# A change to a kernel

A Trainium2 kernel in Tile. Each change is traced through the code before it is run; then its result is given, and at the end why.

## The inputs

From the reference program:

~~~python
kernel_name = 'mk_hybrid_d1_jaxref_r8_64bb93'
~~~

The reference program's inputs, by name, type and shape:

~~~text
L0_attn_a_x: float32 [8, 512, 128]
L0_attn_a_Wq: float32 [128, 128]
L0_attn_a_Wk: float32 [128, 128]
L0_attn_a_Wv: float32 [128, 128]
L0_attn_a_Wb: float32 [16, 128]
L0_attn_a_Wo: float32 [128, 128]
L0_attn_a_conv_q: float32 [128, 4]
L0_attn_a_conv_k: float32 [128, 4]
L0_attn_a_conv_v: float32 [128, 4]
L0_attn_a_o_norm_w: float32 [8]
L0_attn_b_Wq: float32 [128, 128]
L0_attn_b_Wk: float32 [128, 128]
L0_attn_b_Wv: float32 [128, 128]
L0_attn_b_Wo: float32 [128, 128]
L0_attn_b_bo: float32 [128]
L0_ffn_Wg: float32 [128, 8]
L0_ffn_W1: float32 [8, 128, 256]
L0_ffn_W2: float32 [8, 256, 128]
~~~

## The kernel

This version passes the check below. Parts that the changes do not touch are left out, as marked.

~~~python
import math
import re
from contextlib import ExitStack
import concourse.bass as bass
import concourse.tile as tile
from concourse import mybir
from concourse.masks import make_identity
from concourse._compat import with_exitstack
F32 = mybir.dt.float32
BF16 = mybir.dt.bfloat16
I32 = mybir.dt.int32
AF = mybir.ActivationFunctionType
ALU = mybir.AluOpType
AX = mybir.AxisListType
PSUM = bass.MemoryType.PSUM
DRAM = bass.MemoryType.DRAM
P = 128
NH = 16
HD = 8
NB = 8
CH = 64
HB = 4
NE = 8
NF = 256
NBK = 15
V1 = HD + 1
TK = 4
SUB = 4
LANES = 4
LEAD = 4
WTS = 4
GENERAL = 5
SETS = 3
AHEAD = 8
BUSY = 0.7
SUMS_ON_POOL = ()
PREPARED_ON_POOL = ()
VALUES_ON_POOL = ()
ADDED_ON_PE = ()
AHEAD_OF = 0.0
PLANS = 4
FAVOURED = {}
DENSE = ('g6', 'f7', 'g7')
BIG = float(1 << 30)
LN_EPS = 1e-5
ATT_A_EPS = 1e-6
ATT_B_EPS = 1e-5
TABLES = ("exp", "silu", "sqrt")
TABLE_OF = {AF.Exp: "exp", AF.Tanh: "exp", AF.Silu: "silu", AF.Sqrt: "sqrt"}
class Event:
    at = None
    causes = ()
class Stream:
    def __init__(self, state, key, part, steps):
        self.state, self.key, self.part, self.steps = state, key, part, steps
        self.on = None
        self.done = self.spawned = 0
class Weaver:
    def __init__(self, chains, favoured):
        self.chains, self.favoured = chains, favoured
        self.clock = {}
        self.table = None
        self.stream = Stream(None, (), None, None)
        self.now, self.on, self.lag = 0.0, None, 0.0
        self.since, self.causes = 0.0, []
        self.live = []
        self.steps = []
        self.waiting = None
    def took(self, engine, us, lag=0.1, table=None, lands=0.0):
        start = max(self.clock.get(engine, 0.0), self.now if engine == self.on else self.seen())
        if table and table != self.table:
            self.table = table
            start += 1.3
        self.clock[engine] = start + us
        self.steps.append((engine, us, table, self.waited(engine), (self.stream.key, self.stream.done)))
        self.stream.done += 1
        self.now, self.on, self.lag = start + us + lands, engine, lag
        self.since, self.causes = self.now, [(len(self.steps) - 1, lands, lag, engine)]
    def waited(self, engine=None):
        moved = self.now - self.since
        return [(i, us + moved + (0.0 if on == engine else lag)) for i, us, lag, on in self.causes]
    def seen(self):
        return self.now + self.lag
    def goes_on(self, at):
        if at > self.seen():
            self.now, self.on, self.lag = at, None, 0.0
    def joins(self, at, causes):
# ... lines 88 to 94 left out
        for i, us, lag, on in self.causes + [(i, us, 0.0, None) for i, us in causes]:
# ... lines 96 to 98 left out
        self.since = self.now
    def state(self):
        return self.now, self.on, self.lag, self.since, self.causes
    def spawn(self, steps, part=None):
        ended = Event()
        def run():
            yield from steps
            ended.at, ended.causes = self.seen(), self.waited()
        of = self.stream
        self.live.append(Stream(self.state(), (of.key, of.spawned), part or of.part, run()))
        of.spawned += 1
        return ended
    def run(self):
        def start(s):
            at, was_on, lag = s.state[:3]
            if isinstance(s.on, Event):
                return max(at + lag, s.on.at)
            engine = "ACT" if s.on in TABLES else s.on
            at = max(at + (lag if was_on != engine else 0.0), self.clock.get(engine, 0.0))
            return at + (1.3 if s.on in TABLES and s.on != self.table else 0.0)
        def order(s):
            behind = self.chains.get((s.key, s.done), 0.0) + self.favoured.get(s.part, 0)
            return -behind, starts[s]
        while self.live:
# ... lines 123 to 126 left out
            one = min((s for s in able if starts[s] <= soon), key=order)
            if one.on == "PE" and self.waiting:
                self.waiting(starts[one] - self.clock.get("PE", 0.0))
            self.stream = one
# ... lines 131 to 140 left out
    def behind(self):
        length = [step[1] for step in self.steps]
        for n in range(len(length) - 1, -1, -1):
            for i, us in self.steps[n][3]:
                length[i] = max(length[i], self.steps[i][1] + us + length[n])
        return {step[4]: us for step, us in zip(self.steps, length)}
class Slots:
    def __init__(self, weaver, pool, shape, key, n, held=None):
        self.weaver, self.pool, self.shape, self.key, self.held = weaver, pool, shape, key, held
        self.free = [(0.0, i) for i in range(n)]
        self.freed = Event()
        self.causes = {i: () for i in range(n)}
        self.taken = {}
    def take(self, name):
        while not self.free:
            yield self.freed
        at, i = min(self.free)
        self.free.remove((at, i))
        self.weaver.joins(at, self.causes[i])
        if self.held:
            t = self.held[i]
        else:
            t = self.pool.tile(self.shape, F32, tag=f"{self.key}{i}", name=f"{self.key}_{name}")
        self.taken[id(t)] = t, i
        return t
    def give(self, t):
        _, i = self.taken.pop(id(t))
        self.free.append((self.weaver.seen(), i))
        self.causes[i] = self.freed.causes = self.weaver.waited()
        self.freed.at = self.weaver.seen()
        self.freed = Event()
class Shape:
    def __init__(self, shape):
        self.shape = tuple(shape)
    def __getitem__(self, index):
        index = index if isinstance(index, tuple) else (index,)
        kept = [
            len(range(*i.indices(n))) if isinstance(i, slice) else 1
            for i, n in zip(index, self.shape) if not isinstance(i, int)
        ]
        return Shape(kept + list(self.shape[len(index) :]))
    def rearrange(self, pattern, **sizes):
        old, new = (
            [part.strip("()").split() for part in re.findall(r"\(.*?\)|\w+", side)]
            for side in pattern.split("->")
        )
        for parts, n in zip(old, self.shape):
            known = math.prod(sizes[p] for p in parts if p in sizes)
            sizes.update({p: n // known for p in parts if p not in sizes})
        return Shape(math.prod(sizes[p] for p in parts) for parts in new)
    def unsqueeze(self, at):
        return Shape(self.shape[:at] + (1,) + self.shape[at:])
    def to_broadcast(self, shape):
        return Shape(shape)
class Quiet:
    def tile(self, shape, *args, **kw):
        return Shape(shape)
    def value_load(self, *args, **kw):
        return 0
    def __getattr__(self, name):
        return self
    def __call__(self, *args, **kw):
        return self
    def __enter__(self):
        return self
    def __exit__(self, *args):
        pass
class Timed:
    def __init__(self, weaver, engine, key):
        self.weaver, self.engine, self.key = weaver, engine, key
    def __getattr__(self, op):
        call = getattr(self.engine, op)
        def issue(*args, **kw):
            r = call(*args, **kw)
            self.weaver.took(*duration(self.key, op, args, kw))
            return r
        return issue
def free_size(ap):
    n = 1
    for d in ap.shape[1:]:
        n *= d
    return n
# ... lines 223 to 250 left out
def kernel_body(ctx: ExitStack, tc: tile.TileContext, *tensors: bass.AP):
    chains = {}
    for i in range(PLANS):
        weaver = Weaver(chains, {})
        with ExitStack() as nothing:
            merged(nothing, Quiet(), weaver, *(Shape(t.shape) for t in tensors))
        chains = {
            step: us if i == 0 else (us + chains.get(step, us)) / 2
            for step, us in weaver.behind().items()
        }
    merged(ctx, tc, Weaver(chains, FAVOURED), *tensors)
# ... lines 262 to 277 left out
):
    nc = tc.nc
    B, T, D = x.shape
    NCH = T // CH
    ND = NH * HD
    const = ctx.enter_context(tc.tile_pool(name="const", bufs=1))
    dram = ctx.enter_context(tc.tile_pool(name="dram", bufs=2, space=DRAM))
    xp = ctx.enter_context(tc.tile_pool(name="xp", bufs=LEAD + 2))
    work = ctx.enter_context(tc.tile_pool(name="work", bufs=1))
    small = ctx.enter_context(tc.tile_pool(name="small", bufs=1))
    pair = ctx.enter_context(tc.tile_pool(name="pair", bufs=2))
    slots = ctx.enter_context(tc.tile_pool(name="slots", bufs=1))
    ps = ctx.enter_context(tc.tile_pool(name="ps", bufs=1, space=PSUM))
    factors = ps.tile([P, 2, 2, SUB, TK, HD], F32, name="factors")
# ... lines 292 to 297 left out
    ones = const.tile([P, P], BF16, name="ones")
    nc.vector.memset(ones, 1.0)
    wa = const.tile([P, 3 * D + NH], F32, name="wa")
    nc.sync.dma_start(wa, a_wT)
    cw = const.tile([P, 3, 4], F32, name="cw")
    nc.scalar.dma_start(cw, a_conv)
    woa = const.tile([P, D], F32, name="woa")
    nc.scalar.dma_start(woa, a_woT)
    onw = const.tile([P, 1], F32, name="onw")
    nc.scalar.dma_start(onw, a_onorm)
    wg = const.tile([P, NE + 1], F32, name="wg")
    nc.scalar.dma_start(wg[:, 0:NE], f_wg)
    nc.vector.memset(wg[:, NE:], -(float(D) ** -1.5))
    w12 = dram.tile([NE, P, 2 * NF], F32, name="w12", bufs=1)
    wb = const.tile([P, 3 * D], F32, name="wb")
    wob = const.tile([P, D], F32, name="wob")
    bob = const.tile([1, D], F32, name="bob")
    ones1 = const.tile([1, P], F32, name="ones1")
    nc.vector.memset(ones1, 1.0)
    ident = const.tile([P, P], F32, name="ident")
    make_identity(nc, ident)
    centre = const.tile([P, P], F32, name="centre")
    nc.vector.tensor_scalar(centre, ident, 1.0 / D, None, ALU.subtract)
    squares = const.tile([P, D], BF16, name="squares")
    nc.vector.tensor_scalar(woa, woa, onw, None, ALU.mult)
    tri = const.tile([P, P], F32, name="tri")
# ... lines 324 to 328 left out
    hmask = const.tile([P, ND + NH], F32, name="hmask")
# ... lines 330 to 340 left out
    rank = const.tile([P, HB, NE], F32, name="rank")
    for e in range(NE):
        nc.vector.memset(rank[:, :, e : e + 1], float(NE - e))
    earlier = const.tile([P, P], BF16, name="earlier")
    below = const.tile([P, NE + 1, NE], F32, name="below")
    first = const.tile([1, NBK, NE - 1], F32, name="first")
    helds = [const.tile([P, HB + 1, NE], BF16, name=f"held_{i}") for i in range(SETS)]
    rows_by_expert = [
        [dram.tile([NBK * P, D], F32, name=f"{way}_{i}", bufs=1) for way in ("there", "back")]
        for i in range(SETS)
    ]
    def by_row(at):
        return None if isinstance(at, Shape) else bass.IndirectOffsetOnAxis(ap=at, axis=0)
    def blocks(rows):
        return rows.rearrange("(i p) d -> p i d", p=P)
    mhalf = const.tile([P, HB], F32, name="mhalf")
    nc.gpsimd.memset(mhalf, -0.5)
    wc = const.tile([P, 3, 4, D], F32, name="wc")
    late = const.tile([P, NB, 3], F32, name="late")
    nc.gpsimd.memset(late, 0.0)
    sbd = const.tile([P, NB, ND + NH], F32, name="sbd")
    v1s = [const.tile([P, ND + NH], F32, name=f"v1_{i}") for i in range(3)]
    for i in range(3):
        nc.gpsimd.memset(v1s[i][:, ND:], 1.0)
    def held_in(n, shape, key, pool_=slots):
        return Slots(weaver, pool_, shape, key, n)
    banks = held_in(GENERAL, [P, 512], "s", ps)
    long_banks = held_in(7 - GENERAL, [P, 512], "y", ps)
    ys = held_in(4, [P, NB, CH], "y")
    sts = held_in(2, [P, SUB + 1, TK + 1, HD, HD], "st")
    pjs = held_in(2, [P, SUB, TK, HD, V1], "pj")
    pos = held_in(2, [P, 2, SUB, HD, HD], "po")
    mns = held_in(2, [P, 2 * D], "mn")
    phs = held_in(3, [P, 2 * D], "ph")
    vs = Slots(weaver, None, None, "v", 3, v1s)
    kvs = held_in(2, [P, NH, HD, HD], "kv")
    qss = held_in(1, [P, (NH + 2) * HD * HD], "qs")
    qTs = held_in(2, [P, P], "qT")
    nds = held_in(2, [P, ND + NH], "nd")
    dns = held_in(2, [P, NH], "dn")
    xsTs = held_in(3, [P, HB * P], "xsT")
    hTs = held_in(3, [P, HB * P], "hT")
    ybs = held_in(2, [P, HB, D], "yb")
    xns = held_in(LANES + 1, [P, HB, D], "xn")
    ms = [held_in(3, [P, HB, D], f"m{i}") for i in range(SETS)]
    wts = held_in(SETS * WTS, [P, 2 * NF], "wt")
    ahead = [Slots(weaver, None, None, "ahead", AHEAD, list(range(AHEAD))) for _ in range(SETS)]
    sets = Slots(weaver, None, None, "set", SETS, list(range(SETS)))
    def loading_later_weights():
        for w, by in ((wb, b_wT), (wob, b_woT), (bob, b_bo)):
            yield "SP"
            sp.dma_start(w, by)
        fire("wb")
        zero = yield from ms[0].take("zero")
        yield "POOL"
        pool.memset(zero, 0.0)
        yield "POOL"
        pool.memset(earlier, 1.0)
        nc.gpsimd.affine_select(
            out=earlier, in_=earlier, compare_op=ALU.is_gt, fill=0.0, base=0, pattern=[[1, P]],
            channel_multiplier=-1,
        )
        nc.gpsimd.memset(below, 0.0)
        for e in range(1, NE + 1):
            nc.gpsimd.memset(below[:, e, 0:e], 1.0)
        for i in range(NBK):
            nc.gpsimd.memset(first[:, i, :], float(P * i))
        for held in helds:
            nc.gpsimd.memset(held[:, HB, :], 0.0)
        for half in range(2):
            es = slice(half * NE // 2, (half + 1) * NE // 2)
            for to, by in [(slice(0, NF), f_w1[es])] + [
                (slice(NF + f * D, NF + (f + 1) * D), f_w2[es, f * P : (f + 1) * P, :])
                for f in range(2)
            ]:
                yield "SP"
                sp.dma_start(w12[es, :, to], by)
                weaver.took("SP", 1.5)
        for xd, _ in rows_by_expert:
            for g in range(0, NBK, 4):
                n = min(4, NBK - g)
                yield "SP"
                sp.dma_start(blocks(xd)[:, g : g + n, :], zero[:, 0:n, :])
                weaver.now -= 2.6
        weaver.now += 2.6
        ms[0].give(zero)
# ... lines 427 to 445 left out
    def centred(w, n, name):
        pt = yield from banks.take(f"cw_{name}")
        yield "PE"
        pe.matmul(pt[:, 0:n], centre, w, start=True, stop=True)
        yield "ACT"
        act.copy(w, pt[:, 0:n])
        banks.give(pt)
    xts = {}
    done = {}
    def fired(*key):
        return done.setdefault(key, Event())
    def fire(*key):
        fired(*key).at, fired(*key).causes = weaver.seen(), weaver.waited()
    def all_of(events):
        for e in events:
            yield e
    def layer_norm(xt, name, tag):
        st = small.tile([P, HB, 6], F32, tag="st" + tag, name=f"st_{name}")
        mv = small.tile([P, HB, 2], F32, tag="mv" + tag, name=f"mv_{name}")
# ... lines 465 to 468 left out
        rs = small.tile([P, 2, HB], F32, tag="rs" + tag, name=f"rs_{name}")
# ... lines 470 to 475 left out
        xn = work.tile([P, HB, D], F32, tag="xn" + tag, name=f"xn_{name}")
# ... lines 477 to 483 left out
    def inverse_deviation(xt, mean, name, tag):
        ss = small.tile([P, HB], F32, tag="ss" + tag, name=f"ss_{name}")
# ... lines 486 to 491 left out
        rs = small.tile([P, HB], F32, tag="rs" + tag, name=f"rs_{name}")
# ... lines 493 to 497 left out
    def transposed(src, dst, name, n=HB):
        pt = yield from banks.take(f"pt_{name}")
        yield "PE"
        for j in range(n):
            pe.transpose(pt[:, j * P : (j + 1) * P], src[:, j, :], ident)
        yield "ACT"
        act.copy(dst[:, 0 : n * P], pt[:, 0 : n * P])
        banks.give(pt)
    def in_units(dram, c, i):
        return dram[:, c * CH : (c + 1) * CH, :].rearrange("(j i) t d -> i t j d", i=2)[i]
    NS = CH // TK
    ready = {}
    resident = []
    def prepare(c):
        n = f"a{c}"
        scr = dram.tile([3, NB, NH * HD, CH], F32, tag="scr", name=f"scr_{c}")
        scb = dram.tile([NB, NH, CH], F32, tag="scb", name=f"scb_{c}")
        xt = xp.tile([P, HB, D], F32, tag="x", name=f"x_{n}")
# ... lines 516 to 520 left out
        xnT = work.tile([P, NB, CH + 3], F32, tag="xnTa", name=f"xnT_{n}")
# ... lines 522 to 525 left out
        yield "ACT"
        act.copy(xnT[:, :, 0:3], late)
        act.copy(xnT[:, :, 3:], pt.rearrange("p (b t) -> p b t", b=NB))
        banks.give(pt)
        if c + 1 < NCH:
            yield "ACT"
            act.copy(late, xnT[:, :, CH:])
        if c >= 2:
            yield fired("delta", c - 2)
        qk = pair.tile([P, 2, HD, CH], F32, tag="qk", name=f"qk_{c}", bufs=1)
        vv = pair.tile([P, HD, CH], F32, tag="vv", name=f"vv_{c}", bufs=1)
        be = pair.tile([P, CH], F32, tag="be", name=f"be_{c}", bufs=1)
        kq = pair.tile([P, 2, CH, HD], F32, tag="kq", name=f"kq_{c}")
        sq = [pair.tile([P, CH, HD], F32, tag=f"t8{s}", name=f"sq_{c}_{s}", bufs=1) for s in range(2)]
        nrm = pair.tile([P, 2, CH], F32, tag="nrm", name=f"nrm_{c}")
        def beta():
            pb = yield from banks.take(f"pb_{n}")
            bt = yield from ys.take(f"bt_{n}")
            yield "PE"
            pe.matmul(pb[:NH, :], wa[:, 3 * D :], xnT[:, :, 3:], start=True, stop=True)
            yield "exp"
            act.activation(
                bt[:NH], pb[:NH, :].rearrange("p (b t) -> p b t", b=NB), AF.Tanh, scale=0.5
            )
            banks.give(pb)
            yield "SP"
            sp.dma_start(scb.rearrange("b h t -> h b t"), bt[:NH])
            ys.give(bt)
            yield "SP"
            sp.dma_start(be, scb.rearrange("b h t -> (b h) t"))
        def convolved(s):
            yield tapped[0]
            pp = yield from banks.take(f"pp_{n}_{s}")
            for k in range(4):
                yield "PE"
                pe.matmul(
                    pp, wc[:, s, k, :], xnT[:, :, k : k + CH], start=(k == 0), stop=(k == 3)
                )
            y = yield from ys.take(f"{n}_{s}")
            yield "silu"
            act.activation(y, pp.rearrange("p (b t) -> p b t", b=NB), AF.Silu)
            banks.give(pp)
            yield "SP"
            sp.dma_start(scr[s].rearrange("b c t -> c b t"), y)
            ys.give(y)
            yield "SP"
            sp.dma_start(
                qk[:, s] if s < 2 else vv, scr[s].rearrange("b (h d) t -> (b h) d t", d=HD)
            )
            if s < 2:
                yield "ACT"
                act.activation(sq[s].rearrange("p t d -> p d t"), qk[:, s], AF.Square)
                weaver.took("ACT", 0.55)
                yield "ACT"
                act.copy(kq[:, s].rearrange("p t d -> p d t"), qk[:, s])
                weaver.took("ACT", 0.55)
        landed = [spawn(convolved(1)), spawn(convolved(2)), spawn(beta()), spawn(convolved(0))]
        qn, kn = kq[:, 0], kq[:, 1]
        def norms(s):
            yield landed[0 if s else 3]
            yield "DVE"
            dve.tensor_reduce(nrm[:, s], sq[s], AX.X, ALU.add)
            yield "DVE"
            dve.tensor_scalar(nrm[:, s], nrm[:, s], ATT_A_EPS * ATT_A_EPS, None, ALU.max)
        of_queries = spawn(norms(0))
        yield from norms(1)
        rk = pair.tile([P, CH], F32, tag="rk", name=f"rk_{c}", bufs=1)
        yield "sqrt"
        act.activation(rk, nrm[:, 1], AF.Sqrt, scale=4.0)
        yield "DVE"
        dve.reciprocal(rk, rk)
        br = pair.tile([P, CH], F32, tag="br", name=f"br_{c}", bufs=1)
        yield landed[2]
        yield "DVE"
        dve.scalar_tensor_tensor(br, be, 1.0, rk, ALU.add, ALU.mult)
        dve.scalar_tensor_tensor(rk, br, -2.0, rk, ALU.mult, ALU.mult)
        yield "DVE"
        W = pair.tile([P, CH, 2 * HD], F32, tag="W", name=f"W_{c}")
        dve.tensor_tensor(W[:, :, 0:HD], kn, rk.unsqueeze(2).to_broadcast([P, CH, HD]), ALU.mult)
        yield landed[1]
        yield "POOL" if c in VALUES_ON_POOL else "DVE"
        (pool if c in VALUES_ON_POOL else dve).tensor_tensor(
            W[:, :, HD:].rearrange("p t m -> p m t"), vv,
            br.unsqueeze(1).to_broadcast([P, HD, CH]), ALU.mult,
        )
        steps = "p (s i) d -> p s i d"
        W4, k4, q4 = (t.rearrange(steps, i=TK) for t in (W, kn, qn))
        W2, k2 = (t.rearrange(steps, i=2) for t in (W, kn))
        NP = CH // 2
        spare = pair.tile([P, CH, HD], F32, tag="t81", name=f"spare_{c}", bufs=1)
        w01 = spare.rearrange("p t d -> p (t d)").rearrange("p (s d) -> p s d", s=NP)
        pr = spare[:, 0:NP]
        kk = pair.tile([P, CH], F32, tag="kk", name=f"kk_{c}", bufs=1)
        yield "DVE"
        dve.tensor_tensor(pr, W2[:, :, 1, 0:HD], k2[:, :, 0, :], ALU.mult)
        yield "DVE"
        dve.tensor_reduce(kk[:, 0:NP], pr, AX.X, ALU.add)
        yield "DVE"
        dve.tensor_tensor(
            w01, W2[:, :, 0, :], kk[:, 0:NP].unsqueeze(2).to_broadcast([P, NP, 2 * HD]), ALU.mult
        )
        yield "DVE"
        dve.tensor_tensor(W2[:, :, 1, :], W2[:, :, 1, :], w01, ALU.add)
        pr = spare.rearrange("p (s i j) d -> p s i j d", i=2, j=2)
        for i in range(2):
            yield "DVE"
            dve.tensor_tensor(
                pr[:, :, i], k4[:, :, 0:2, :],
                W4[:, :, 2 + i, 0:HD].unsqueeze(2).to_broadcast([P, NS, 2, HD]), ALU.mult,
            )
        kk2 = kk.rearrange("p (s i j) -> p s i j", i=2, j=2)
        yield "DVE"
        dve.tensor_reduce(kk2, pr, AX.X, ALU.add)
        taken = spare.rearrange("p (s i w) d -> p s i (w d)", i=2, w=2)
        for j in range(2):
            yield "POOL" if c in PREPARED_ON_POOL else "DVE"
            (pool if c in PREPARED_ON_POOL else dve).tensor_tensor(
                taken, W4[:, :, j, :].unsqueeze(2).to_broadcast([P, NS, 2, 2 * HD]),
                kk2[:, :, :, j].unsqueeze(3).to_broadcast([P, NS, 2, 2 * HD]), ALU.mult,
            )
            yield "DVE"
            dve.tensor_tensor(W4[:, :, 2:4, :], W4[:, :, 2:4, :], taken, ALU.add)
        qks = pair.tile([P, TK, NS], F32, tag="qk0", name=f"qk0_{c}")
        def of_q():
            yield of_queries
            pq = pair.tile([P, CH, HD], F32, tag="t80", name=f"pq_{c}", bufs=1)
            pq = pq.rearrange("p (i s) d -> p i s d", i=TK)
            for to, i, j in ((0, 0, 0), (1, 1, 1), (2, 1, 0), (3, 2, 3)):
                yield "POOL"
                pool.tensor_tensor(pq[:, to], q4[:, :, i, :], k4[:, :, j, :], ALU.mult)
            yield "DVE"
            dve.tensor_reduce(qks, pq, AX.X, ALU.add)
        products = spawn(of_q())
        ready[c] = W4, k4, q4, nrm, qks
        fire("ready", c)
        yield products
    tapped = []
    def preparing():
# ... lines 664 to 671 left out
                def centring():
                    yield from centred(wg[:, 0:NE], NE, "wg")
                    yield fired("wb")
                    yield from centred(wb, 3 * D, "wb")
# ... lines 676 to 680 left out
        t = pair.tile([P, 2, HD, CH], F32, tag="qk", name="wqk", bufs=1)
        flat += [t[:, i].rearrange("p d t -> p (d t)") for i in range(2)]
        for i in range(2):
            t = pair.tile([P, CH, HD], F32, tag=f"t8{i}", name=f"w8{i}", bufs=1)
            flat.append(t.rearrange("p t d -> p (t d)"))
        for e in range(NE):
            yield "SP"
            sp.dma_start(flat[e][:, 0 : 2 * NF], w12[e])
            weaver.now -= 2.6
        weaver.now += 8.0
        yield from all_of([spawn(centred(flat[e][:, 0:NF], NF, f"w1_{e}")) for e in range(NE)])
        resident.extend(flat)
        fire("resident")
    oTs = {}
    def projections(c, g, Wp):
        pj = yield from pjs.take(f"{c}_{g}")
        Wk = factors[:, g % 2, 0]
        def values():
            yield "ACT"
            act.copy(Wk, Wp[:, g * SUB : (g + 1) * SUB, :, 0:HD])
            yield "ACT"
            act.copy(pj[:, :, :, :, HD], Wp[:, g * SUB : (g + 1) * SUB, :, HD:])
        return pj, Wk, spawn(values(), ("values",))
    def recurring():
        after = yield from sts.take("0_0")
        nc.vector.memset(after[:, 0, TK], 0.0)
        for c in range(NCH):
            yield ("recur", c)
            yield fired("ready", c)
            if c >= 3:
                yield fired("added", c - 3)
            Wp, knp, qnp, nrm, qk = ready.pop(c)
            vns = []
            o = pair.tile([P, CH, HD], F32, tag="o", name=f"o_{c}")
            op = o.rearrange("p (s i) m -> p s i m", i=TK)
            summed = []
            next_pj, next_Wk, next_values = yield from projections(c, 0, Wp)
            for g in range(NS // SUB):
                s0 = g * SUB
                st = after
                last = c + 1 == NCH and g + 1 == NS // SUB
                if not last:
                    after = yield from sts.take(f"{c}_{g + 1}")
                pj = next_pj
                yield next_values
                Wk = next_Wk
                vg = factors[:, g % 2, 1]
                if g + 1 < NS // SUB:
                    next_pj, next_Wk, next_values = yield from projections(c, g + 1, Wp)
                for s in range(SUB):
                    S = st[:, s, TK]
                    yield "DVE"
                    dve.tensor_tensor(
                        pj[:, s, :, :, 0:HD],
                        S.unsqueeze(1).to_broadcast([P, TK, HD, HD]),
                        Wk[:, s].unsqueeze(2).to_broadcast([P, TK, HD, HD]),
                        ALU.mult,
                    )
                    yield "DVE"
                    dve.tensor_reduce(vg[:, s], pj[:, s], AX.X, ALU.add)
                    yield "DVE"
                    dve.tensor_tensor(
                        st[:, s, 0:TK],
                        vg[:, s].unsqueeze(3).to_broadcast([P, TK, HD, HD]),
                        knp[:, s0 + s].unsqueeze(2).to_broadcast([P, TK, HD, HD]),
                        ALU.mult,
                    )
                    terms = st[:, s].rearrange("p i m d -> p m d i")
                    yield "DVE"
                    if s + 1 < SUB or last:
                        dve.tensor_reduce(st[:, s + 1, TK], terms, AX.X, ALU.add)
                        weaver.took("DVE", 0.2)
                    else:
                        dve.tensor_reduce(after[:, 0, TK], terms, AX.X, ALU.add)
                        weaver.took("DVE", 0.2)
                pjs.give(pj)
                def outputs(
                    st=st, c=c, g=g, s0=s0, op=op, qnp=qnp, vns=vns, vg=vg,
                    copied=None if last else after
                ):
                    def keep():
                        weaver.goes_on(weaver.now + 2.0)
                        if c > 0:
                            yield fired("vn", c - 1)
                        if not vns:
                            vns.append(pair.tile([P, NS, TK, HD], F32, tag="vn", name=f"vn_{c}", bufs=1))
                        yield "ACT"
                        act.copy(vns[0][:, s0 : s0 + SUB], vg)
                    kept = spawn(keep())
                    if copied is not None:
                        yield "POOL"
                        pool.tensor_copy(st[:, SUB, TK], copied[:, 0, TK])
                    def output(i):
                        po = yield from pos.take(f"{c}_{g}_{i}")
                        for j in range(2):
                            yield "POOL"
                            pool.tensor_tensor(
                                po[:, j], st[:, i : i + SUB, TK],
                                qnp[:, s0 : s0 + SUB, 2 * i + j, :].unsqueeze(2)
                                .to_broadcast([P, SUB, HD, HD]),
                                ALU.mult,
                            )
                        to = op[:, s0 : s0 + SUB, 2 * i : 2 * i + 2, :].rearrange("p s j m -> p j s m")
                        if c in SUMS_ON_POOL:
                            for w in (4, 2, 1):
                                a, b = po[:, :, :, :, 0:w], po[:, :, :, :, w : 2 * w]
                                yield "POOL"
                                if w > 1:
                                    pool.tensor_tensor(a, a, b, ALU.add)
                                else:
                                    pool.tensor_tensor(
                                        to, po[:, :, :, :, 0], po[:, :, :, :, 1], ALU.add
                                    )
                        else:
                            yield "DVE"
                            dve.tensor_reduce(to, po, AX.X, ALU.add)
                        pos.give(po)
                    yield from all_of([spawn(output(i)) for i in range(2)] + [kept])
                    sts.give(st)
                summed.append(spawn(outputs(), ("outputs",)))
            fire("recurred", c)
            fire("tail", c)
            spawn(ending(c, vns, o, op, nrm, qk, summed), ("ending",))
    def ending(c, vns, o, op, nrm, qk, summed):
        by = [qk[:, i].unsqueeze(2).to_broadcast([P, NS, HD]) for i in range(TK)]
        yield from all_of(summed)
        if c > 0:
            yield fired("delta", c - 1)
        vn = vns[0]
        oc = pair.tile([P, NS, TK, HD], F32, tag="so", name=f"oc_{c}", bufs=1)
        yield "DVE"
        dve.tensor_tensor(
            oc[:, :, 0:2, :], vn[:, :, 0:2, :],
            qk[:, 0:2].rearrange("p i s -> p s i").unsqueeze(3).to_broadcast([P, NS, 2, HD]),
            ALU.mult,
        )
# ... lines 817 to 822 left out
        so = pair.tile([P, CH, HD], F32, tag="so", name=f"so_{c}", bufs=1)
        yield "ACT"
        act.activation(so, o, AF.Square)
        rms = pair.tile([P, CH], F32, tag="rms", name=f"rms_{c}", bufs=1)
        yield "DVE"
        dve.tensor_reduce(rms, so, AX.X, ALU.add)
        dve.scalar_tensor_tensor(rms, nrm[:, 0], ATT_A_EPS * HD * HD, rms, ALU.mult, ALU.add)
        yield "sqrt"
        act.activation(rms, rms, AF.Sqrt, scale=1.0 / HD)
        yield "DVE"
        dve.reciprocal(rms, rms)
        on = pair.tile([P, HD, CH], F32, tag="so", name=f"on_{c}", bufs=1)
        dve.tensor_tensor(
            on.rearrange("p m t -> p t m"), o, rms.unsqueeze(2).to_broadcast([P, CH, HD]), ALU.mult
        )
        if c >= 2:
            yield fired("added", c - 2)
        sco = dram.tile([NB, NH * HD, CH], F32, tag="sco", name=f"sco_{c}")
        yield "SP"
        sp.dma_start(sco.rearrange("b (h m) t -> (b h) m t", m=HD), on)
        oT = work.tile([P, NB, CH], F32, tag="oT", name=f"oT_{c}", bufs=2)
        yield "SP"
# ... lines 845 to 847 left out
    def all_experts(xt, xnT, wk, hots, name, tag, m_):
        cb = small.tile([P, HB, NE], F32, tag="base" + tag, name=f"cb_{name}")
        yield "DVE"
        dve.tensor_tensor(
            hots, hots, wk.unsqueeze(3).to_broadcast([P, 2, HB, NE]), ALU.mult
        )
        dve.tensor_tensor(
# ... lines 855 to 857 left out
        scw = dram.tile([NE, HB * P], F32, tag="scw", name=f"scw_{name}")
        def spread():
# ... lines 860 to 862 left out
            cT = small.tile([HB * NE, P], F32, tag="cT", name=f"cT_{name}", bufs=2)
            yield "ACT"
            act.copy(cT, pt[0 : HB * NE, 0:P])
            banks.give(pt)
            yield "SP"
# ... lines 868 to 892 left out
        py = yield from long_banks.take(f"py_{name}")
# ... lines 894 to 906 left out
            def second(i=i, e=e, f=f, ph=ph, hT=hT, before=summed):
                yield "ACT"
                act.activation(hT, ph, AF.Relu)
                banks.give(ph)
                if before:
                    yield before
                yield "PE"
                pe.matmul(
                    py, resident[e][:, NF + f * D : NF + (f + 1) * D], hT,
                    start=(i == 0), stop=(i == 2 * NE - 1),
                )
                hTs.give(hT)
# ... lines 919 to 933 left out
    def moe(xt, name, tag):
# ... lines 935 to 940 left out
        held, m_ = helds[own], ms[own]
# ... lines 942 to 949 left out
        def tl(key):
            return small.tile(shape, F32, tag=key + tag, name=f"{key}_{name}")
        def row(key):
            return small.tile([P, HB], F32, tag=key + tag, name=f"{key}_{name}")
        def over_experts(r):
            return r.unsqueeze(2).to_broadcast(shape)
        lg = pl[:, 0 : HB * (NE + 1)].rearrange("p (b e) -> p b e", b=HB)[:, :, 0:NE]
        mean = small.tile([P, HB], F32, tag="mean" + tag, name=f"mean_{name}")
# ... lines 958 to 960 left out
        def deviation(tag=tag):
            scales["rs"] = yield from inverse_deviation(xt, mean, name, tag)
        scaling = spawn(deviation())
        hots = small.tile([P, 2, HB, NE], F32, tag="hots" + tag, name=f"hots_{name}")
        def first_of_largest(p, k):
            m, hot = row(f"m{k}"), hots[:, k]
            yield "DVE"
            dve.tensor_reduce(m, p, AX.X, ALU.max)
            dve.tensor_tensor(hot, p, over_experts(m), ALU.is_ge)
            dve.tensor_tensor(hot, hot, rank, ALU.mult)
            r = row(f"r{k}")
            yield "DVE"
            dve.tensor_reduce(r, hot, AX.X, ALU.max)
            dve.tensor_tensor(hot, hot, over_experts(r), ALU.is_equal)
            return m
# ... lines 976 to 985 left out
        wk = small.tile([P, 2, HB], F32, tag="wk" + tag, name=f"wk_{name}")
# ... lines 987 to 1008 left out
        def count():
            yield "PE"
            pe.matmul(pc, earlier, held, start=True, stop=False)
            for b in range(HB):
                pe.matmul(
                    pc[:, b + 1 :, :], ones, held[:, b : b + 1, :].to_broadcast([P, HB - b, NE]),
                    start=False, stop=(b == HB - 1),
                )
        def weigh():
            yield from relative()
            shift = small.tile([P, 2, HB], F32, tag="shift" + tag, name=f"shift_{name}")
# ... lines 1020 to 1036 left out
        up = small.tile([P, NE], F32, tag="up" + tag, name=f"up_{name}")
        yield "DVE"
        dve.tensor_scalar(up, pc[:, HB, :], P / 2 - 0.5, BIG, ALU.add, ALU.add)
        upto = small.tile([P, NE + 1, NE], F32, tag="upto", name=f"upto_{name}", bufs=2)
# ... lines 1041 to 1043 left out
        off = small.tile([P, NE + 1], F32, tag="off" + tag, name=f"off_{name}")
# ... lines 1045 to 1052 left out
        rowf = small.tile([P, 2 * HB], F32, tag="rowf" + tag, name=f"rowf_{name}")
        dve.tensor_reduce(rowf, hots.rearrange("p k b e -> p (k b) e"), AX.X, ALU.add)
        rows = small.tile([P, 2 * HB], I32, tag="rows" + tag, name=f"rows_{name}")
        loaded, turns = {}, {}
        def weights():
            ended = small.tile([1, NBK, NE - 1], F32, tag="ended" + tag, name=f"ended_{name}")
            ef = small.tile([1, NBK], F32, tag="ef" + tag, name=f"ef_{name}")
            ei = small.tile([1, NBK], I32, tag="ei" + tag, name=f"ei_{name}")
# ... lines 1061 to 1099 left out
        weaver.now = there
        xsTs_ = {}
        def sorted_rows(g):
            n = min(4, NBK - g)
            xs = yield from m_.take(f"xs_{name}_{g}")
            yield "SP"
            sp.dma_start(xs[:, 0:n, :], blocks(xd)[:, g : g + n, :])
            xsT = yield from xsTs.take(f"{name}_{g}")
            yield from transposed(xs, xsT, f"{name}_{g}", n)
            m_.give(xs)
            xsTs_[g] = xsT
# ... lines 1111 to 1151 left out
            def put(g=g, n=n, py=py):
                yb = yield from ybs.take(f"{name}_{g}")
                yield "ACT"
                act.copy(yb[:, 0:n, :], py[:, 0 : n * P].rearrange("p (b d) -> p b d", b=n))
                long_banks.give(py)
                yield "SP"
                sp.dma_start(blocks(yd)[:, g : g + n, :], yb[:, 0:n, :])
                ybs.give(yb)
# ... lines 1160 to 1172 left out
            def add(g=g, back=back):
                weaver.goes_on(back)
                yield "DVE"
                dve.tensor_tensor(xt, xt, g, ALU.add)
                m_.give(g)
# ... lines 1178 to 1181 left out
        po = yield from banks.take(f"po_{name}")
# ... lines 1183 to 1238 left out
        def by_q(g):
            pc = yield from banks.take(f"pc_{n}_{g}")
            yield "PE"
            pe.matmul(pc, tri, kvf[:, g * 512 : (g + 1) * 512], start=True, stop=True)
            yield "DVE"
            dve.tensor_tensor(
                qs[:, g * 512 : (g + 1) * 512].rearrange("p (h e d) -> p h e d", h=nh, e=HD),
                pc.rearrange("p (h e d) -> p h e d", h=nh, e=HD),
                q[:, g * nh : (g + 1) * nh].unsqueeze(2).to_broadcast([P, nh, HD, HD]),
                ALU.mult,
            )
            banks.give(pc)
        def by_q_itself():
            pk = yield from banks.take(f"pk_{n}")
            yield "PE"
            pe.matmul(pk[:, 0:D], tri, ph[:, D:], start=True, stop=True)
            yield "DVE"
            dve.tensor_tensor(qs[:, 1024:], pk[:, 0:D], ph[:, 0:D], ALU.mult)
            banks.give(pk)
        def turn():
            yield from transposed(ph.rearrange("p (i d) -> p i d", i=2), qT, f"q_{n}", 1)
# ... lines 1260 to 1296 left out
        def keep():
            if c + 1 < NCH:
                sb = sbd[:, 2 * j : 2 * j + 2, :]
                for i in range(2):
                    rows = slice(i * CH, (i + 1) * CH)
                    pu = yield from banks.take(f"pu_{n}_{i}")
                    yield "PE"
                    pe.matmul(
                        pu[:, 0 : ND + NH], ph[rows, D:], v1[rows], start=True, stop=(c == 0)
                    )
                    if c > 0:
                        pe.matmul(pu[:, 0 : ND + NH], ident, sb[:, i], start=False, stop=True)
                    yield "DVE"
                    dve.tensor_tensor(sb[:, i], pu[:, 0 : ND + NH], hmask, ALU.mult)
                    banks.give(pu)
                fire("state", c, j)
            phs.give(ph)
            vs.give(v1)
        spawn(keep())
    def linear_attention(c, xt, tag):
# ... lines 1317 to 1326 left out
        mean = small.tile([P, HB], F32, tag="mean" + tag, name=f"mean_{n}")
# ... lines 1328 to 1331 left out
        nrs = small.tile([P, HB], F32, tag="nrs" + tag, name=f"nrs_{n}")
# ... lines 1333 to 1335 left out
        yield from all_of([spawn(attend(c, j, xnT, rs, nrs, att)) for j in range(HB)])
# ... lines 1337 to 1357 left out
    def keep_busy(gap):
        if gap < 0.6 or not banks.free:
            return
        at, i = min(banks.free)
        gap -= max(0.0, at - weaver.clock.get("PE", 0.0))
        n = int(BUSY * gap / 0.22)
        if n > 0:
            banks.free.remove((at, i))
            pt = ps.tile([P, 4, P], F32, tag=f"s{i}", name="busy")
# ... lines 1367 to 1373 left out
    weaver.waiting = keep_busy
# ... lines 1375 to 1380 left out
_OUTS = [((8, 512, 128), "float32")]
def kernel(**inputs):
# ... lines 1383 to 1389 left out
    laid = {
# ... lines 1391 to 1394 left out
        "a_onorm": _np.tile(g[a + "o_norm_w"], NH)[:, None],
# ... lines 1396 to 1404 left out
    for name, v in laid.items():
        v = _np.ascontiguousarray(v)
        arrays[f"in_{name}_dram"] = v
        args.append(nc.dram_tensor(f"in_{name}_dram", v.shape, _mybir.dt.from_np(v.dtype), kind="ExternalInput").ap())
    for i, (shape, dtype) in enumerate(_OUTS):
        dt = _mybir.dt.from_np(_np.dtype(dtype))
        args.append(nc.dram_tensor(f"out_{i}_dram", shape, dt, kind="ExternalOutput").ap())
# ... lines 1412 to 1416 left out
~~~

## The check

Each version is built for the chip and then run in the instruction-level simulator with its race detector on. The run must end, and the outputs must be finite and agree with the reference within bounds. A version can fail by a data race, a semaphore race, a deadlock, NaN or inf, wrong values, a read of memory that it has not written, or a refusal by the build. The simulator fills memory that was never written with NaN and refuses most reads of bytes that still belong to an earlier tile. Tile gives a tile its slot at its first write; tiles of one tag take their slots in the order in which the code first writes them, while other ready work may be reordered; a deadlock over slots is found when the kernel is built. The race detector takes semaphore waits and drains, with what follows from them, as order. Queue order serves between TensorE's matmuls and transposes, except in the row-tile case below; on another engine it does not order a compute instruction's write after an earlier compute instruction's read, whatever the distance. It also counts as data races, when nothing orders them, two engines on one PSUM bank and 32-partition quadrant, reads included; two matmuls from different row tiles of one tiling mode into one bank and quadrant; and two Pool instructions in which different Q7 cores both read or both write the same 16 partitions, the cores being counted from each operand's start partition. A wait on an engine's compute instruction covers its earlier compute instructions. Most reads of SBUF or PSUM bytes last written under another tensor's name are refused, padding included.

## Change 1, to the kernel above

~~~diff
--- before.py
+++ after.py
@@ -40,6 +40,7 @@
 AHEAD_OF = 0.0
 PLANS = 4
 FAVOURED = {}
+FORMS = "AABBCCAA"
 DENSE = ('g6', 'f7', 'g7')
 BIG = float(1 << 30)
 LN_EPS = 1e-5
@@ -367,7 +368,7 @@
     banks = held_in(GENERAL, [P, 512], "s", ps)
     long_banks = held_in(7 - GENERAL, [P, 512], "y", ps)
     ys = held_in(4, [P, NB, CH], "y")
-    sts = held_in(2, [P, SUB + 1, TK + 1, HD, HD], "st")
+    sts = held_in(2, [P, SUB + 1, (TK + 1) * HD * HD], "st")
     pjs = held_in(2, [P, SUB, TK, HD, V1], "pj")
     pos = held_in(2, [P, 2, SUB, HD, HD], "po")
     mns = held_in(2, [P, 2 * D], "mn")
@@ -383,7 +384,7 @@
     ybs = held_in(2, [P, HB, D], "yb")
     xns = held_in(LANES + 1, [P, HB, D], "xn")
     ms = [held_in(3, [P, HB, D], f"m{i}") for i in range(SETS)]
-    wts = held_in(SETS * WTS, [P, 2 * NF], "wt")
+    wts = held_in(SETS * WTS - 2, [P, 2 * NF], "wt")
     ahead = [Slots(weaver, None, None, "ahead", AHEAD, list(range(AHEAD))) for _ in range(SETS)]
     sets = Slots(weaver, None, None, "set", SETS, list(range(SETS)))
     def loading_later_weights():
@@ -536,6 +537,9 @@
         vv = pair.tile([P, HD, CH], F32, tag="vv", name=f"vv_{c}", bufs=1)
         be = pair.tile([P, CH], F32, tag="be", name=f"be_{c}", bufs=1)
         kq = pair.tile([P, 2, CH, HD], F32, tag="kq", name=f"kq_{c}")
+        kt = None
+        if FORMS[c] != "A":
+            kt = pair.tile([P, NS, HD, TK], F32, tag="kt", name=f"kt_{c}")
         sq = [pair.tile([P, CH, HD], F32, tag=f"t8{s}", name=f"sq_{c}_{s}", bufs=1) for s in range(2)]
         nrm = pair.tile([P, 2, CH], F32, tag="nrm", name=f"nrm_{c}")
         def beta():
@@ -579,6 +583,12 @@
                 yield "ACT"
                 act.copy(kq[:, s].rearrange("p t d -> p d t"), qk[:, s])
                 weaver.took("ACT", 0.55)
+                if s and kt is not None:
+                    yield "ACT"
+                    act.copy(
+                        kt.rearrange("p s d i -> p d s i"),
+                        qk[:, s].rearrange("p d (s i) -> p d s i", i=TK),
+                    )
         landed = [spawn(convolved(1)), spawn(convolved(2)), spawn(beta()), spawn(convolved(0))]
         qn, kn = kq[:, 0], kq[:, 1]
         def norms(s):
@@ -604,10 +614,16 @@
         dve.tensor_tensor(W[:, :, 0:HD], kn, rk.unsqueeze(2).to_broadcast([P, CH, HD]), ALU.mult)
         yield landed[1]
         yield "POOL" if c in VALUES_ON_POOL else "DVE"
-        (pool if c in VALUES_ON_POOL else dve).tensor_tensor(
-            W[:, :, HD:].rearrange("p t m -> p m t"), vv,
-            br.unsqueeze(1).to_broadcast([P, HD, CH]), ALU.mult,
-        )
+        if c % 2:
+            (pool if c in VALUES_ON_POOL else dve).tensor_tensor(
+                W[:, :, HD:].rearrange("p t m -> p m t"), vv,
+                br.unsqueeze(1).to_broadcast([P, HD, CH]), ALU.mult,
+            )
+        else:
+            (pool if c in VALUES_ON_POOL else dve).tensor_tensor(
+                W[:, :, HD:], vv.rearrange("p m t -> p t m"),
+                br.unsqueeze(2).to_broadcast([P, CH, HD]), ALU.mult,
+            )
         steps = "p (s i) d -> p s i d"
         W4, k4, q4 = (t.rearrange(steps, i=TK) for t in (W, kn, qn))
         W2, k2 = (t.rearrange(steps, i=2) for t in (W, kn))
@@ -656,7 +672,7 @@
             yield "DVE"
             dve.tensor_reduce(qks, pq, AX.X, ALU.add)
         products = spawn(of_q())
-        ready[c] = W4, k4, q4, nrm, qks
+        ready[c] = W4, k4, q4, nrm, qks, kt
         fire("ready", c)
         yield products
     tapped = []
@@ -701,15 +717,20 @@
             yield "ACT"
             act.copy(pj[:, :, :, :, HD], Wp[:, g * SUB : (g + 1) * SUB, :, HD:])
         return pj, Wk, spawn(values(), ("values",))
+    def state(st, form):
+        if form == "B":
+            return st.rearrange("p s (m d i) -> p s m d i", m=HD, d=HD)[:, :, :, :, TK]
+        return st[:, :, TK * HD * HD :].rearrange("p s (m d) -> p s m d", d=HD)
     def recurring():
         after = yield from sts.take("0_0")
-        nc.vector.memset(after[:, 0, TK], 0.0)
+        nc.vector.memset(state(after, FORMS[0])[:, 0], 0.0)
         for c in range(NCH):
             yield ("recur", c)
             yield fired("ready", c)
             if c >= 3:
                 yield fired("added", c - 3)
-            Wp, knp, qnp, nrm, qk = ready.pop(c)
+            Wp, knp, qnp, nrm, qk, kt = ready.pop(c)
+            form = FORMS[c]
             vns = []
             o = pair.tile([P, CH, HD], F32, tag="o", name=f"o_{c}")
             op = o.rearrange("p (s i) m -> p s i m", i=TK)
@@ -725,10 +746,14 @@
                 yield next_values
                 Wk = next_Wk
                 vg = factors[:, g % 2, 1]
+                if form != "A":
+                    vg = vg.rearrange("p s i m -> p s (i m)").rearrange("p s (m i) -> p s i m", i=TK)
+                last_of_unit = g + 1 == NS // SUB
+                next_form = FORMS[c + 1] if last_of_unit and not last else form
                 if g + 1 < NS // SUB:
                     next_pj, next_Wk, next_values = yield from projections(c, g + 1, Wp)
                 for s in range(SUB):
-                    S = st[:, s, TK]
+                    S = state(st, form)[:, s]
                     yield "DVE"
                     dve.tensor_tensor(
                         pj[:, s, :, :, 0:HD],
@@ -738,25 +763,48 @@
                     )
                     yield "DVE"
                     dve.tensor_reduce(vg[:, s], pj[:, s], AX.X, ALU.add)
+                    n_terms = TK + 1 if form == "B" else TK
+                    terms = st[:, s, 0 : n_terms * HD * HD]
                     yield "DVE"
-                    dve.tensor_tensor(
-                        st[:, s, 0:TK],
-                        vg[:, s].unsqueeze(3).to_broadcast([P, TK, HD, HD]),
-                        knp[:, s0 + s].unsqueeze(2).to_broadcast([P, TK, HD, HD]),
-                        ALU.mult,
-                    )
-                    terms = st[:, s].rearrange("p i m d -> p m d i")
+                    if form == "A":
+                        dve.tensor_tensor(
+                            terms.rearrange("p (i m d) -> p i m d", i=TK, m=HD),
+                            vg[:, s].unsqueeze(3).to_broadcast([P, TK, HD, HD]),
+                            knp[:, s0 + s].unsqueeze(2).to_broadcast([P, TK, HD, HD]),
+                            ALU.mult,
+                        )
+                    else:
+                        dve.tensor_tensor(
+                            terms.rearrange("p (m d i) -> p m d i", m=HD, d=HD)[:, :, :, 0:TK],
+                            vg[:, s].rearrange("p i m -> p m i").unsqueeze(2)
+                            .to_broadcast([P, HD, HD, TK]),
+                            kt[:, s0 + s].unsqueeze(1).to_broadcast([P, HD, HD, TK]),
+                            ALU.mult,
+                        )
+                    if s + 1 < SUB or last:
+                        to = state(st, form)[:, s + 1]
+                    else:
+                        to = state(after, next_form)[:, 0]
                     yield "DVE"
-                    if s + 1 < SUB or last:
-                        dve.tensor_reduce(st[:, s + 1, TK], terms, AX.X, ALU.add)
+                    if form == "A":
+                        dve.tensor_reduce(
+                            to, st[:, s].rearrange("p (i m d) -> p m d i", i=TK + 1, m=HD), AX.X, ALU.add
+                        )
                         weaver.took("DVE", 0.2)
+                    elif form == "B":
+                        dve.tensor_reduce(
+                            to, terms.rearrange("p (m d i) -> p m d i", m=HD, d=HD), AX.X, ALU.add
+                        )
                     else:
-                        dve.tensor_reduce(after[:, 0, TK], terms, AX.X, ALU.add)
-                        weaver.took("DVE", 0.2)
+                        part = small.tile([P, HD, HD], F32, tag="part", name=f"part_{c}_{g}_{s}")
+                        dve.tensor_reduce(
+                            part, terms.rearrange("p (m d i) -> p m d i", m=HD, d=HD), AX.X, ALU.add
+                        )
+                        dve.tensor_tensor(to, part, S, ALU.add)
                 pjs.give(pj)
                 def outputs(
                     st=st, c=c, g=g, s0=s0, op=op, qnp=qnp, vns=vns, vg=vg,
-                    copied=None if last else after
+                    form=form, next_form=next_form, copied=None if last else after
                 ):
                     def keep():
                         weaver.goes_on(weaver.now + 2.0)
@@ -769,13 +817,13 @@
                     kept = spawn(keep())
                     if copied is not None:
                         yield "POOL"
-                        pool.tensor_copy(st[:, SUB, TK], copied[:, 0, TK])
+                        pool.tensor_copy(state(st, form)[:, SUB], state(copied, next_form)[:, 0])
                     def output(i):
                         po = yield from pos.take(f"{c}_{g}_{i}")
                         for j in range(2):
                             yield "POOL"
                             pool.tensor_tensor(
-                                po[:, j], st[:, i : i + SUB, TK],
+                                po[:, j], state(st, form)[:, i : i + SUB],
                                 qnp[:, s0 : s0 + SUB, 2 * i + j, :].unsqueeze(2)
                                 .to_broadcast([P, SUB, HD, HD]),
                                 ALU.mult,
@@ -832,9 +880,14 @@
         yield "DVE"
         dve.reciprocal(rms, rms)
         on = pair.tile([P, HD, CH], F32, tag="so", name=f"on_{c}", bufs=1)
-        dve.tensor_tensor(
-            on.rearrange("p m t -> p t m"), o, rms.unsqueeze(2).to_broadcast([P, CH, HD]), ALU.mult
-        )
+        if c % 2:
+            dve.tensor_tensor(
+                on.rearrange("p m t -> p t m"), o, rms.unsqueeze(2).to_broadcast([P, CH, HD]), ALU.mult
+            )
+        else:
+            dve.tensor_tensor(
+                on, o.rearrange("p t m -> p m t"), rms.unsqueeze(1).to_broadcast([P, HD, CH]), ALU.mult
+            )
         if c >= 2:
             yield fired("added", c - 2)
         sco = dram.tile([NB, NH * HD, CH], F32, tag="sco", name=f"sco_{c}")
~~~

### Trace

1. The hunks, in order.
- `FORMS = "AABBCCAA"`: one letter per chunk `c`.
- `sts`: shape becomes `[P, SUB + 1, 320]`, the same bytes.
- `wts`: 12 slots become 10, tags `wt0` to `wt9`.
- `kt`: new `pair` tile `[P, NS, HD, TK]`, tag `kt`, 2 slots, for chunks 2 to 5.
- `convolved`: one more `act.copy`, `qk[:, 1]` into `kt`.
- `W[:, :, HD:]`: even chunks put the transposed view on the input.
- `ready[c]` carries `kt`.
- `state(st, form)`: new view; the first memset goes through it.
- `vg`: new view of the PSUM tile `factors` for forms B and C; `next_form`.
- The product, the reduce, the new tile `part`, and one more VectorE add in form C.
- `outputs`: the Pool copy and products go through `state`.
- `on`: even chunks put the transposed view on the input.

2. Counts. `T = 512`, `CH = 64`, so `NCH = 8`, the length of `FORMS`. `NS = 16`, so `g` runs 0 to 3. `FORMS[c + 1]` is read only when `last_of_unit and not last`, so with `c` at most 6. `NS` is assigned before `prepare` is defined.

3. Do the views survive the planning runs on `Shape`? `"p s (m d i) -> p s m d i"` on (128, 5, 320) with `m=8, d=8` gives `i = 5`; the index `TK = 4` drops it, leaving (128, 5, 8, 8). The other branch slices 256: to 64 elements, (128, 5, 8, 8). `kt.rearrange` has single names only. `duration` is partly left out.

4. `kt`. Output view `p d s i` is (128, 8, 16, 4) with steps 4, 32, 1; the input `p d (s i)` has the same shape. So `kt[p, s, d, i] = qk[p, 1, d, 4s + i]`, which is `k4[p, s, i, d]`. All 512 elements are written. Is the write traced before the reads? It ends `convolved(1)`, which is `landed[0]`; `norms(1)` yields it before `fire("ready", c)`. Both operands are SBUF on ScalarE, three free dims.

5. Slots of `kt`: `kt_2`, `kt_3` take the two slots, `kt_4` needs `kt_2` released. Its last reader is the product of chunk 2 in `recurring`. `prepare(4)` passes `yield fired("delta", c - 2)` first, and `ending(2)` is spawned only after that loop. The firing of `delta` itself is in lines left out. `kq`, with readers in the same loop, has the same two slots, and `kt` has none later.

6. Form A, chunks 0, 1, 6, 7. Terms `(i m d)` fill 0 to 255 of row `s`, the state sits at 256 to 319, and the reduce views the row as `m d i` with `i = 5`. These are the old addresses of `st[:, s, 0:TK]` and `st[:, s, TK]`. The memset zeroes 256 to 319 of row 0.

7. Form B, chunks 2, 3. Element `(m, d, i)` lies at `40m + 5d + i`. `n_terms = 5`; the product writes `[:, :, :, 0:TK]`, leaving `i = 4`, which is `S`. The value is `vg[i, m] * kt[d, i]`, as in form A. The reduce sums five entries into `state(st, "B")[:, s + 1]`, step 5, in another row. Every byte read in row `s` is written: four fifths by the product, one fifth by the previous reduce. `(m, d)` with steps 40 and 5 keeps `S.unsqueeze(1)` at three free dims.

8. Form C, chunks 4, 5. `n_terms = 4`; terms lie at `32m + 4d + i` in 0 to 255, and `state` falls to the 256: branch, so no overlap. `part` takes the sum of four, then `dve.tensor_tensor(to, part, S, ALU.add)` adds the state. `part` is fully written before its read. Tag `part` has one slot, 32 tiles in turn, writer and reader both on VectorE in code order; Tile places the waits between reduce and add, and before the next write.

9. Changes of form. At `c = 1, g = 3, s = 3`, `next_form = "B"`: the reduce writes row 0 of `after` at step 5, and chunk 2 reads `state(st, "B")[:, 0]`. At `c = 3` the write goes to 256: and chunk 4 reads there; at `c = 5` likewise for A. The copy reads `state(copied, next_form)[:, 0]` and writes `state(st, form)[:, SUB]`, which `output(1)` reads as rows 1 to 4 under `form`. Both are bound as defaults. At `c = 7, g = 3`, `last` writes row 4 in form A and `copied` is `None`.

10. `vg` in PSUM. The view places `vg[s, i, m]` at `32s + 4m + i`. The reduce writes fp32 through it, a legal 4-byte write; the product reads `p m i` from it as its only PSUM input; `act.copy(vns[0][:, s0 : s0 + SUB], vg)` reads the same view as `s i m`, so `vn` keeps its order. `factors` is 512 fp32, one bank, shared by ScalarE and VectorE. The Trainium skill, PSUM — Partial Sum Buffer, warns that two engines on one bank and quadrant collide even on reads; Tile serializes same-bank pairs within a tensor, and the engines and count of accesses are unchanged.

11. Does the overwrite of `vg` two groups later get traced before `keep` reads it? Group `g + 2` needs an `sts` slot taken at the start of `g + 1`, and `sts.give(st)` follows `all_of(... + [kept])`. With two slots, that take waits for the `keep` of group `g`, whatever the new timings are.

12. Pool accesses. In form B the copy's source, step 5 in row 0 of `after`, interleaves with the product's writes there. The elements are disjoint; where ranges are treated as overlapping, Tile adds a wait, and the Pool copy needs only the earlier reduce, so no cycle forms. All Pool operands are SBUF from partition 0. The Pool write of row 4 before the Pool read is a tile dependency.

13. The two parity hunks. `W[t, 8 + m] = vv[m, t] * br[t]` with shapes (128, 64, 8); `on[m, t] = o[t, m] * rms[t]` with (128, 8, 64). Same values as the odd branch.

14. Space per partition: `kt` adds 2 × 2048, `part` 256, two `wt` slots free 2 × 2048; net +256 bytes. The total cannot be formed from the printed lines.

15. Can 10 `wts` slots stall? `Slots.take` waits on `freed`, and a tag is reused only after `give`, which keeps the traced order sound. The takers, `weights` and `expert`, are partly left out; the printed lines show no cycle.

16. Weighing. No printed line gives a wrong address, an unwritten read or an illegal operand. What remains possible is a stall over `wts` or a refusal for 256 bytes. The riskiest new access is the read of the state after a change of form, closed by `to = state(after, next_form)[:, 0]`. The version is expected to pass.

Verdict before the run: it passes the check (chance of passing: 82 in 100).

### Result

The version passed the check.

## Why change 1 passed

A near version deadlocked:

~~~text
DeadlockException: Deadlock detected!
Tile kt_3_1850 (needed by I-2145, InstTensorCopy from kernel.py::215) is waiting for a slot of tag 'kt' of pool 'pair' (bufs=1); all of that tag's slots are held by kt_2_1158.
Tile wt_f1_11_2334 (needed by I-2341, InstDMACopy from kernel.py::215) is waiting for a slot of tag 'wt4' of pool 'slots' (bufs=1); all of that tag's slots are held by wt_f1_0_1984.
If the tiles on a line above must be live at the same time, raise bufs= for their tag or give some of them another tag.
  line 1465, in kernel: with _tile.TileContext(nc) as tc:
~~~

From that version to this one:

~~~diff
--- before.py
+++ after.py
@@ -385,5 +385,5 @@
     xns = held_in(LANES + 1, [P, HB, D], "xn")
     ms = [held_in(3, [P, HB, D], f"m{i}") for i in range(SETS)]
-    wts = held_in(SETS * WTS - 1, [P, 2 * NF], "wt")
+    wts = held_in(SETS * WTS - 2, [P, 2 * NF], "wt")
     ahead = [Slots(weaver, None, None, "ahead", AHEAD, list(range(AHEAD))) for _ in range(SETS)]
     sets = Slots(weaver, None, None, "set", SETS, list(range(SETS)))
@@ -540,5 +540,5 @@
         kt = None
         if FORMS[c] != "A":
-            kt = pair.tile([P, NS, HD, TK], F32, tag="kt", name=f"kt_{c}", bufs=1)
+            kt = pair.tile([P, NS, HD, TK], F32, tag="kt", name=f"kt_{c}")
         sq = [pair.tile([P, CH, HD], F32, tag=f"t8{s}", name=f"sq_{c}_{s}", bufs=1) for s in range(2)]
         nrm = pair.tile([P, 2, CH], F32, tag="nrm", name=f"nrm_{c}")
~~~

The place most open to a break is the slot count of the new tile. `kt = pair.tile([P, NS, HD, TK], F32, tag="kt", name=f"kt_{c}")` gives no `bufs`, so it takes the two slots of the pool `pair`.

The code lets preparation run one chunk ahead: in the printed lines, `prepare(c)` waits for an earlier chunk's event only at `yield fired("delta", c - 2)`, so `prepare(3)` may write `kt_3` while the recurrence of chunk 2 still reads `kt[:, s0 + s]`. Two `kt` tiles can be live at once. Tile gives a tile its slot at its first write, so with one slot the copy into `kt_3` waits for the last product of chunk 2. With two, `kt_4` is the first to reuse a slot, and it is traced behind the `delta` event of chunk 2.

The near version had `bufs=1` on that line. Its message states the rule: `kt_3_1850` waits for tag `kt`, whose slot is held by `kt_2_1158`, and tiles live together need more slots. The message does not print the whole cycle; likely chunk 2's readers stood behind the blocked copy. The waiting `wt4` tile is likely held up by the same cycle: this version passes with 10 `wts` slots against 11 there. Both lines changed together, and `bufs=1` with 10 is not run. Tile finds such a deadlock while building, so no program results.

On a chip. No chip run of this version is shown, and a pass in the simulator leaves that open.

The trace in hindsight. Step 5 decided it: two slots for `kt`, with `kt_4` behind the `delta` wait of chunk 2. It rested partly on left-out lines, where `delta` is fired, and said so. The result settles the doubts that steps 14 and 15 left open: the net 256 bytes per partition fit, and 10 `wts` slots do not stall, though their takers are partly left out. Step 16 ranked the state read at a change of form as the riskiest access; the near version shows that the slot count of `kt` was the closer risk.

To carry over. When a change adds a tile that a producer stage writes and a later stage reads, count how many chunks ahead the producer may run and check that the tile's tag has a slot for each tile live at once.
